# A change to a kernel

A Trainium2 kernel in raw Bass. Each change is traced through the code before it is run; then its result is given, and at the end why.

## The inputs

From the reference program:

~~~python
kernel_name = 'mk_flamingo_gated_d2_seqx_r8_ea58e5'
~~~

The reference program's inputs, by name, type and shape:

~~~text
x: float32 [64, 64, 256]
ctx_2048: float32 [64, 64, 256]
g_xattn: float32 [2]
g_ffn: float32 [2]
L0_xattn_gamma: float32 []
L0_ffn_w1: float32 [1024, 256]
L0_ffn_w2: float32 [256, 1024]
L1_xattn_decay: float32 []
L1_xattn_W_in: float32 [256, 256]
L1_xattn_b_in: float32 [256]
L1_xattn_W_out: float32 [256, 256]
L1_xattn_b_out: float32 [256]
L1_xattn_gamma: float32 [256]
L1_xattn_beta: float32 [256]
L1_ffn_Wg: float32 [8, 256]
L1_ffn_W1: float32 [896, 256]
L1_ffn_W2: float32 [256, 896]
L1_ffn_W3: float32 [896, 256]
L1_ffn_A1: float32 [8, 32, 256]
L1_ffn_B1: float32 [8, 896, 32]
L1_ffn_A2: float32 [8, 32, 896]
L1_ffn_B2: float32 [8, 256, 32]
L1_ffn_A3: float32 [8, 32, 256]
L1_ffn_B3: float32 [8, 896, 32]
~~~

## The kernel

This version passes the check below. Parts that the changes do not touch are left out, as marked.

~~~python
from contextlib import ExitStack
import concourse.bass as bass
from concourse import mybir
ALU = mybir.AluOpType
ACT = mybir.ActivationFunctionType
AX = mybir.AxisListType
BF16 = mybir.dt.bfloat16
F32 = mybir.dt.float32
U32 = mybir.dt.uint32
P = 128
NB, S, D = 64, 64, 256
TILES = NB * S // P
# ... lines 13 to 27 left out
def at_least(eng, sem, value):
    if value > 0:
        eng.wait_ge(sem, value)
# ... lines 31 to 36 left out
def attention(nc, t, ctx):
    with ExitStack():
        sem = t["att"]
        def sb(name, shape, dt=F32):
            return ctx.enter_context(nc.sbuf_tensor(name, shape, dt))
# ... lines 42 to 92 left out
        def sync(sp):
# ... lines 94 to 97 left out
            def load_values(j):
                at_least(sp, sem("v_copied"), 2 * j)
# ... lines 100 to 108 left out
            def load_pack(T):
                u, s = T % 2, T % SLOTS
                sp.wait_ge(sem(f"parts_out{u}"), 32 * (T // 2 + 1))
                at_least(sp, sem("s2_head"), PER_TILE * (T - SLOTS + 1))
# ... lines 113 to 126 left out
            def store_pv(j):
# ... lines 128 to 134 left out
                at_least(sp, sem("inverse"), j - 1)
# ... lines 136 to 145 left out
            def load_ratio(j):
                u = j % 2
                sp.wait_ge(sem(f"pv_out{u}"), 32 * (j // 2 + 1))
                at_least(sp, sem("x_done"), j)
# ... lines 150 to 187 left out
        def gpsimd(pool):
# ... lines 189 to 206 left out
            def rate(T):
                u = T % 2
                pool.wait_ge(sem("mean_var"), T + 1)
                at_least(pool, sem("z"), T - 1)
# ... lines 211 to 222 left out
            def split_maxima(T):
                flat = neg_max[:, T % 2, :, :, :].rearrange("p b h m -> p b (h m)")
                pool.wait_ge(sem("max_done"), HEADS * (T + 1))
                at_least(pool, sem("neg_turned"), T)
                nc.gpsimd.tensor_copy(neg_parts[:, :, 0, :], flat).then_inc(sem("neg_parts"), 1)
                pool.wait_ge(sem("neg_parts"), 2 * T + 1)
                nc.gpsimd.tensor_tensor(neg_parts[:, :, 1, :], flat, neg_parts[:, :, 0, :], ALU.subtract
                                        ).then_inc(sem("neg_parts"), 1)
            def copy_values(T):
# ... lines 232 to 234 left out
                at_least(pool, sem("pv_done"), 4 * (T - 1))
# ... lines 236 to 275 left out
        def scalar(act):
            def normalize(T):
                act.wait_ge(sem("rate"), 3 * T + 3)
                rows_in(act, T)
                at_least(act, sem("parts"), 2 * T)
                nc.scalar.activation(z[:, :], x[:, T, :], ACT.Identity, scale=rstd[:, T % 2, 1:2], bias=rstd[:, T % 2, 2:3]
                                     ).then_inc(sem("z"), 1)
            def copy_maxima(T):
# ... lines 284 to 286 left out
                if T == TOTALS:
                    nc.scalar.copy(t["total"][:, :], s2[:, place_of_maxima[T] % 3, 480:482]).then_inc(prep("total"), 1)
                bank = s2[0:64, place_of_maxima[T] % 3, 0:64].bitcast(BF16)
                nc.scalar.copy(neg_rows[:, T % 2, :], bank).then_inc(sem("neg_rows"), 1)
            def copy_pv(U):
# ... lines 292 to 297 left out
                nc.scalar.copy(pv_sb[:, j % 2, u, T % 2, :], pv[:, u, :]).then_inc(sem("pv_sb"), 1)
# ... lines 299 to 307 left out
            for i in range(HEADS_ALL):
                m, at = divmod(i, PER_TILE)
                act.wait_ge(sem("s2_head"), i + 1)
                if i % 4 == 0:
                    at_least(act, sem("pv_done"), i // 4 - PROBS // 4 + 1)
# ... lines 313 to 324 left out
        def vector(dve):
            def statistics(T):
                rows_in(dve, T)
                at_least(dve, sem("mean_var"), T)
                nc.vector.bn_stats(stat6[:, :], x[:, T, :]).then_inc(sem("stats"), 1)
                dve.wait_ge(sem("stats"), T + 1)
                at_least(dve, sem("rate"), 3 * (T - 1))
# ... lines 332 to 351 left out
            for n in range(HEADS_ALL // 2):
# ... lines 353 to 355 left out
                if p == 0:
                    at_least(dve, sem("neg_parts"), 2 * T - 2)
# ... lines 358 to 367 left out
                    nc.vector.tensor_reduce(t["part"][:, j:j + 1], t["nat"][("w1", "w2")[j]][:, :, :], AX.XY, ALU.add,
                                            apply_absolute_value=True).then_inc(prep("wsum"), 1)
            return invert
        def tensor(pe):
            pe.wait_ge(sem("identb"), 1)
            def step(i):
                j, r = i + LEAD, None
                if j < HEADS_ALL:
# ... lines 376 to 380 left out
                    if b1 == 0:
                        at_least(pe, sem("max_done"), n - 1)
# ... lines 383 to 387 left out
                        pe.wait_ge(sem(f"neg_in{T % 2}"), 32 * (T // 2 + 1))
                    wait_for_place(pe, r)
                for k in range(2):
                    if i >= 0:
                        last = nc.tensor.matmul(s2[:, r % 3, k * D:(k + 1) * D], second[rows2, 1, k * P:(k + 1) * P],
                                                second[rows2, 0, :], start=True, stop=True)
                        if k == 1:
                            last.then_inc(sem("s2_head"), 1)
                    if j < HEADS_ALL:
                        last = nc.tensor.matmul(s1[:, 2 * (n % 2) + b1, k * D:(k + 1) * D],
                                                first[rows1, 0, k * P:(k + 1) * P], first[rows1, 1, :], start=True, stop=True)
                        if b1 == k == 1:
                            last.then_inc(sem("s1_done"), 1)
            def turn_maxima(T):
                pe.wait_ge(sem("neg_parts"), 2 * T + 2)
                wait_for_place(pe, place_of_maxima[T])
                if T == TOTALS:
                    pe.wait_ge(prep("wsum"), 2)
                    for j in range(2):
                        nc.tensor.matmul(s2[:, place_of_maxima[T] % 3, 480 + j:481 + j], t["ones"][:, :], t["part"][:, j:j + 1],
                                         start=True, stop=True)
                nc.tensor.transpose(s2[0:64, place_of_maxima[T] % 3, 0:64].bitcast(BF16),
                                    neg_parts[:, :, :, :].rearrange("p b i c -> p (b i c)"), identb[:, :]
                                    ).then_inc(sem("neg_turned"), 1)
            def values(k, a):
                T, q = divmod(k, 4)
                u, g = divmod(q, 2)
                if a == 0:
                    pe.wait_ge(sem("exp_done"), 4 * k + 4)
                    if q == 0:
                        pe.wait_ge(sem("v_copied"), T + 1)
                    if g == 0:
                        at_least(pe, sem("pv_sb"), 2 * T + u)
                for e in range(2):
                    for b in range(2):
                        h, j = 4 * e + 2 * g + u, 2 * b + e
                        last = nc.tensor.matmul(pv[32 * j:32 * j + 32, u, :], vT[:, T % 2, a, b, h, :],
                                                probs[:, (4 * k + 2 * e + b) % PROBS, a, :],
                                                start=(g == a == 0), stop=(g == a == 1), skip_group_check=True)
                if a == 1:
                    last.then_inc(sem("pv_done"), 1)
            def heads(start, end):
                for i in range(start, end):
                    if i < HEADS_ALL:
                        step(i)
                    if (i + 19) % PER_TILE == 0 and 0 <= (i + 19) // PER_TILE < TILES:
                        turn_maxima((i + 19) // PER_TILE)
                    for g, a, after in ((0, 0, 7), (0, 1, 9), (1, 0, 10), (1, 1, 12)):
                        U, off = divmod(i - after, 8)
                        if off == 0 and 0 <= U < FOURS // 2:
                            values(2 * U + g, a)
            return heads
        return {"sync": sync, "gpsimd": gpsimd, "scalar": scalar, "vector": vector, "tensor": tensor}
CT = 4
CHUNKS = TILES // CT
N = CT * P
# ... lines 444 to 450 stand in the diff
    "a_ps": 4, "a_hi": 4, "a_lo": 4, "a_masked": 8, "f0": 7, "fd": 7, "silu": 14, "gated": 14, "weighted": 14,
    "mixed": 7, "g1_hi": 7, "gc_hi": 7, "g1_lo": 7, "gc_lo": 7, "p_ps": 4, "p_read": 4, "m_hi": 2, "m_lo": 2,
    "dve_main": 2, "down": 4, "out_sb": 4, "stored": 16,
}
def tokens(nc, t, ctx):
    with ExitStack():
        sem, att, prep = t["tok"], t["att"], t["prep"]
        nat = t["nat"]
        def sb(name, shape, dt=F32):
            return ctx.enter_context(nc.sbuf_tensor(name, shape, dt))
        def need(eng, name, c, k):
            at_least(eng, sem(name), c * PER[name] + k)
        xres, identb, ident = t["x"], t["identb"], t["ident"]
        st6 = sb("st6", [P, CT, 6])
        mv = sb("mv", [P, CT, 2])
        sm = sb("sm", [P, 17, CT])
        powers = sb("exponents", [P, 3, CT])
        d4 = sb("d4", [P, CT, D])
        xq = sb("xq", [P, CT, D], BF16)
        xqT = sb("xqT", [P, 2, N], BF16)
# ... lines 471 to 477 stand in the diff
        y4 = d4
        xT_hi, xT_lo, mask, rw_rows = t["xT_hi"], t["xT_lo"], t["mask"], t["rw_rows"]
        logits = sb("logits", [P, CT, E])
        top = sb("top", [P, CT, 8])
        top_i = sb("top_i", [P, CT, 8], U32)
        top_f = sb("top_f", [P, CT, 2])
        experts = sb("experts", [P, CT, E])
        onehot = sb("onehot", [P, CT, E])
        rw = sb("rw", [P, CT, 2])
        rw_rest = sb("rw_rest", [P, CT, 2])
        gpack = sb("gpack", [P, CT, 32], BF16)
        gT = sb("gT", [32, N], BF16)
        sel = sb("sel", [32, 6, P], BF16)
        sel_ones = y2[0:32, 0, :].bitcast(BF16).rearrange("p (a b) -> p a b", b=P)
        taken = [0]
        def main(size):
            taken[0] += size
            return t["main"][:, taken[0] - size:taken[0]]
        def halves(n):
            return main(n * N // 2).bitcast(BF16).rearrange("p (a b) -> p a b", b=N)
        a_hi, a_lo = halves(4), halves(4)
        am = main(4 * 2 * 2 * N // 2).bitcast(BF16).rearrange("p (q s b n) -> p q s b n", q=4, s=2, b=2)
        sil, gated, w0, w1, wc = (main(2 * N).rearrange("p (a b) -> p a b", b=N) for _ in range(5))
        g1_hi, g1_lo, gc_hi, gc_lo = (halves(FT) for _ in range(4))
        pm = [sil[:, 0, :], sil[:, 1, :], gated[:, 0, :]]
        m_hi, m_lo = a_hi, a_lo
        out_sb = wc[:, :, :].rearrange("p a (b d) -> p (a b) d", d=D)
        X, Y = t["bank"][:, 0:4, :], t["bank"][:, 4:8, :]
        Y0b = Y[:, 0, :].bitcast(BF16)
        Y3b = Y[:, 3, :].bitcast(BF16)
        BANKS = (2, 3, 0, 1)
        SCALES = (10, 16)
        ORDER = [(0, 0)] + [o for f in range(1, FT) for o in ((f, 0), (f - 1, 1))] + [(FT - 1, 1)]
        AT = {o: n for n, o in enumerate(ORDER)}
        def xrow(c, j):
            return xres[:, c * CT + j, :]
        def xchunk(c):
            return xres[:, c * CT:(c + 1) * CT, :].rearrange("p a l -> p (a l)")
        def xchunk4(c):
            return xres[:, c * CT:(c + 1) * CT, :]
        def flat(ap):
            return ap.rearrange("p a b -> p (a b)")
        SPLIT = ("W1", "A1", "A3", "W3", "B1", "B3", "B2", "W2", "A2")
        wide, ones, tmp = (t[n] for n in ("wide", "ones", "tmp"))
        kvs, kvsT, uT, bcol, brow = (t[n] for n in ("z", "kvsT", "uT", "bcol", "brow"))
        SUMMARIES = ((t["rest"], 8), (t["summ"], NB))
        KVS, S_OUT = (X[:, 1, 0:D], X[:, 2, 0:D]), (X[:, 1, D:2 * D], X[:, 2, D:2 * D])
        def kvsT_out(k, m):
            return X[:, 0, 128 * k + 64 * m:128 * k + 64 * m + SUMMARIES[k][1]]
        def u_out(k, m):
            return X[:, 0, 256 + 128 * k + 64 * m:256 + 128 * k + 64 * m + SUMMARIES[k][1]]
        def constants(pool):
            consts = sem("consts")
            nc.gpsimd.memset(sel_ones[:, :, :], 1.0).then_inc(consts, 1)
            nc.gpsimd.memset(gpack[:, :, :], 0.0).then_inc(consts, 1)
            nc.gpsimd.iota(top_i[:, :, :], pattern=[[0, CT], [1, E]], base=0, channel_multiplier=0).then_inc(consts, 1)
# ... lines 534 to 553 left out
                count[0] += 1
                ins.then_inc(prep("decay"), 1)
                dve.wait_ge(prep("decay"), count[0])
            V.memset(t["ones"][:, :], 1.0).then_inc(prep("ones"), 1)
            link(V.memset(t["unit"][:, :], 1.0))
            link(V.memset(wide[:, :], 0.0))
            dve.wait_ge(att("expd"), 1)
            link(V.tensor_scalar(tmp[:, 1:2], t["expd"][:, :], 1.0, None, ALU.add))
            link(V.reciprocal(tmp[:, 2:3], tmp[:, 1:2]))
            link(V.tensor_scalar(t["decays"][:, :], t["unit"][:, :], tmp[:, 2:3], None, ALU.mult))
            link(V.tensor_tensor_scan(t["decays"][:, :], t["decays"][:, :], t["unit"][:, :], 0.0, ALU.mult, ALU.add))
            link(V.tensor_reduce(tmp[:, 3:4], t["decays"][:, :], AX.X, ALU.add))
            link(V.tensor_scalar(tmp[:, 4:5], tmp[:, 3:4], 1.0 / S, None, ALU.mult))
            dve.wait_ge(prep("in_last"), 16)
            for b in range(2):
                link(V.tensor_tensor(powers[:, b, :], powers[:, b, :], t["decays"][:, :], ALU.mult))
            link(V.tensor_reduce(tmp[:, 5:7], powers[:, :, :], AX.X, ALU.add))
            V.tensor_scalar(wide[:, 62:64], tmp[:, 5:7], 1.0 / S, None, ALU.mult).then_inc(prep("wide"), 1)
        t["decayed"] = decayed
        heads_of = attention(nc, t, ctx)
        block = ctx.enter_context(nc.Block())
        def run(step):
            for c in range(CHUNKS - 2):
                step(c, c + 1, c + 2)
            step(CHUNKS - 2, CHUNKS - 1, None)
            step(CHUNKS - 1, None, None)
        @block.sync
        def _(sp):
            store_inverse, load_ratio, store_pv = heads_of["sync"](sp)
            def load(n):
                sp.dma_start(nat[n][:, :, :], t[n + "_dram"]).then_inc(prep("in_" + n), 16)
            def store_summaries(k, first, end):
                sp.wait_ge(prep("summ"), k + 1)
                sp.dma_start(t["summ_dram"][first:end], SUMMARIES[k][0][first:end, :].unsqueeze(1).to_broadcast(
                    [end - first, HEADS, D])).then_inc(prep("summ_out"), 16)
            def summaries(e):
                need(sp, "hq", e, CT)
                for j in range(CT):
                    src = t["summ_dram"][(e * CT + j) * 2:(e * CT + j) * 2 + 2, :, :].rearrange("b h l -> (b h) l")
                    sp.dma_start(summ[:, j, :], src.unsqueeze(0).to_broadcast([DH, 2 * HEADS, D])).then_inc(sem("summ_in"), 16)
            LAST = TILES // 2 - 1
            sp.wait_ge(prep("ternary"), 2)
            for n in ("W1", "W3", "A1"):
                load(n)
            store_inverse(LAST - 1)
            load_ratio(LAST - 1)
            sp.wait_ge(att("pv_done"), HEADS_ALL // 4)
            for n in ("A3", "B1", "B3"):
                load(n)
            store_pv(LAST)
            store_summaries(0, 0, 8)
            sp.wait_ge(prep("summ_out"), 16)
            summaries(0)
            sp.wait_ge(prep("kvs"), 2)
            load("W2")
            load("A2")
            store_inverse(LAST)
# ... lines 611 to 618 stand in the diff
                    sp.dma_start(t["out_dram"][:, c * CT:(c + 1) * CT, :], out_sb[:, :, :]).then_inc(sem("stored"), 16)
                else:
                    for j in range(CT):
                        need(sp, "out_sb", c, j + 1)
                        sp.dma_start(t["out_dram"][:, c * CT + j, :], out_sb[:, j, :]).then_inc(sem("stored"), 16)
            run(step)
            sp.wait_ge(sem("stored"), 16 * (CHUNKS - 1 + CT))
        @block.gpsimd
        def _(pool):
            gain, add, copy_values = heads_of["gpsimd"](pool)
            def rstd(c, mv_name, name, k, count="pool_pre", shift=False):
                need(pool, mv_name, c, 1)
                nc.gpsimd.tensor_scalar(sm[:, 1, :], mv[:, :, 1], EPS, 1.0, ALU.add, ALU.mult).then_inc(sem(count), 1)
                if shift:
                    nc.gpsimd.tensor_scalar(sm[:, 2, :], mv[:, :, 0], -1.0, 1.0, ALU.mult, ALU.mult).then_inc(sem(count), 1)
                    k += 1
                need(pool, count, c, k)
                nc.gpsimd.tensor_tensor(sm[:, 0, :], sm[:, 1, :], powers[:, 0, :], ALU.pow
                                        ).then_inc(sem(count if shift else name), 1)
                if shift:
                    need(pool, count, c, k + 1)
                    nc.gpsimd.tensor_tensor(sm[:, 1, :], sm[:, 2, :], sm[:, 0, :], ALU.mult).then_inc(sem(name), 1)
            def weigh(c, o):
                f, slot = ORDER[o]
                need(pool, "gated", c, o + 1)
                if slot == 0:
                    need(pool, "mixed", c, max(f - 1, 0))
                    nc.gpsimd.tensor_tensor(w0[:, f % 2, :], gated[:, o % 2, :], rw_rows[:, 0, :], ALU.mult
                                            ).then_inc(sem("weighted"), 1)
                else:
                    need(pool, "g1_lo", c, max(f - 1, 0))
                    nc.gpsimd.tensor_tensor(w1[:, f % 2, :], gated[:, o % 2, :], rw_rows[:, 1, :], ALU.mult
                                            ).then_inc(sem("weighted"), 1)
                    need(pool, "weighted", c, o + 1)
                    need(pool, "gc_lo", c, max(f - 1, 0))
                    if f == 0:
                        need(pool, "stored", c, 0)
                    nc.gpsimd.tensor_tensor(wc[:, f % 2, :], w0[:, f % 2, :], w1[:, f % 2, :], ALU.add
                                            ).then_inc(sem("mixed"), 1)
            def begin_rate(c):
                need(pool, "mv1", c, 1)
                nc.gpsimd.tensor_tensor(sm[:, 2, :], mv[:, :, 1], powers[:, 1, :], ALU.pow).then_inc(sem("pool_begin"), 1)
                need(pool, "pool_begin", c, 1)
                rstd(c, "mv1", "pow1", 2, "pool_begin")
            def begin_rounded(c):
                need(pool, "q_in", c, 1)
                need(pool, "xqT_ps", c, 0)
                nc.gpsimd.tensor_scalar(flat(xq[:, :, :]), flat(d4[:, :, :]), -ROUND, 1.0, ALU.add, ALU.mult
# ... lines 667 to 673 stand in the diff
                if c is not None:
                    need(pool, "spread", c, 6)
                    if c == 0:
                        add(TILES // 2 - 1)
                    weigh(c, 0)
                for s in range(1, FT):
                    if e is not None and s <= 4:
                        hidden_rounded(e, s - 1)
                    if e is not None and s == 5:
                        need(pool, "ssq", e, 4)
                        nc.gpsimd.tensor_tensor(sm[:, 9, :], sm[:, 8, :], powers[:, 1, :], ALU.pow
                                                ).then_inc(sem("norm2"), 1)
                    if c is not None:
                        weigh(c, 2 * s - 1)
                    if g is not None and s == 4:
                        begin_rate(g)
                    if e is not None and s == FT - 1:
                        rstd(e, "mv2", "rstd2", 1, shift=True)
                    if c is not None:
                        weigh(c, 2 * s)
                    if g is not None and s == 5:
                        begin_rounded(g)
                if c is not None:
                    weigh(c, 2 * FT - 1)
                if e is not None:
                    rstd(e, "mv3", "rstd3", 4)
                    rstd(e, "mv4", "rstd4", 5, shift=True)
                    need(pool, "gap", e, 1)
                    nc.gpsimd.tensor_tensor(sm[:, 12, :], powers[:, 2, :], sm[:, 11, :], ALU.pow).then_inc(sem("exp_gap"), 1)
            LAST = TILES // 2 - 1
            begin_rate(0)
            gain(LAST - 2)
            copy_values(TILES - 1)
            begin_rounded(0)
            begin_rate(1)
            add(LAST - 2)
            begin_rounded(1)
            gain(LAST - 1)
            for j in range(CT):
                hidden_rounded(0, j)
            need(pool, "ssq", 0, 4)
            nc.gpsimd.tensor_tensor(sm[:, 9, :], sm[:, 8, :], powers[:, 1, :], ALU.pow).then_inc(sem("norm2"), 1)
            add(LAST - 1)
            rstd(0, "mv2", "rstd2", 1, shift=True)
            gain(LAST)
            rstd(0, "mv3", "rstd3", 4)
            rstd(0, "mv4", "rstd4", 5, shift=True)
            need(pool, "gap", 0, 1)
            nc.gpsimd.tensor_tensor(sm[:, 12, :], powers[:, 2, :], sm[:, 11, :], ALU.pow).then_inc(sem("exp_gap"), 1)
            run(step)
        @block.scalar
        def _(act):
            copy_pv = heads_of["scalar"](act)
            def silu(c, o):
                f, slot = ORDER[o]
                need(act, "fd" if slot else "f0", c, f + 1)
                need(act, "gated", c, o - 1)
                if o == 0:
                    need(act, "m_lo", c, 0)
                nc.scalar.activation(sil[:, o % 2, :], X[:, 2 * (f % 2), :], ACT.Silu).then_inc(sem("silu"), 1)
            def high(c, f):
                if c == f == 0:
                    act.wait_ge(prep("lo"), len(SPLIT))
                need(act, "weighted", c, AT[f, 1] + 1)
                need(act, "p_ps", c, 0)
                nc.scalar.copy(g1_hi[:, f, :], w1[:, f % 2, :]).then_inc(sem("g1_hi"), 1)
                need(act, "mixed", c, f + 1)
                need(act, "down", c, 0)
                nc.scalar.copy(gc_hi[:, f, :], wc[:, f % 2, :]).then_inc(sem("gc_hi"), 1)
            def a_high(c, q):
                need(act, "a_ps", c, q + 1)
                if q == 0:
                    need(act, "a_masked", c, 0)
                    need(act, "down", c, 0)
                nc.scalar.copy(a_hi[:, q, :], X[:, q, :]).then_inc(sem("a_hi"), 1)
            def spread(c):
                need(act, "m_lo", c, 0)
                need(act, "mixed", c, 0)
                for v in range(6):
                    need(act, "spread_ps", c, v + 1)
                    dst = mask[:, v, :] if v < 4 else rw_rows[:, v - 4, :]
                    nc.scalar.copy(dst, Y[:, 2 + v % 2, :]).then_inc(sem("spread"), 1)
            def x_turned(c):
                need(act, "xqT_ps", c, 1)
                need(act, "hp", c, 0)
                nc.scalar.copy(flat(xqT[:, :, :]), Y0b).then_inc(sem("xqT"), 1)
            def hidden(c, j):
                need(act, "hp", c, j + 1)
                need(act, "hq", c, j - 1)
                if j == 0:
                    need(act, "logits_ps", c, 0)
                    need(act, "x_lo", c, 0)
                if j == 1:
                    need(act, "ys", c, 0)
                need(act, "ssq", c, j)
                nc.scalar.activation(h[:, j % 2, :], flat(Y[:, 1:3, :]), ACT.Gelu, scale=sm[:, SCALES[c % 2], j:j + 1]
                                     ).then_inc(sem("gelu"), 1)
                need(act, "gelu", c, j + 1)
                nc.scalar.activation(junk[:, :], h[:, j % 2, :], ACT.Square, accum_out=sm[:, 8, j:j + 1]
# ... lines 773 to 780 stand in the diff
                need(act, "xq", c, 0)
                for j in range(CT):
                    last = nc.scalar.activation(d4[:, j, :], xrow(c, j), ACT.Identity, scale=1.0, bias=sm[:, 7, j:j + 1])
                last.then_inc(sem("centered"), 1)
            def normed(c, rate, name):
                need(act, rate, c, 1)
                for j in range(CT):
                    last = nc.scalar.activation(y4[:, j, :], xrow(c, j), ACT.Identity, scale=sm[:, 0, j:j + 1],
                                                bias=sm[:, 1, j:j + 1])
                last.then_inc(sem(name), 1)
            def z_turned(c):
                need(act, "zT", c, 1)
                need(act, "hq", c, CT - 1)
                nc.scalar.copy(flat(xTf[:, :, :]), flat(Y[:, 1:3, :])).then_inc(sem("xTf"), 1)
                need(act, "xTf", c, 1)
                nc.scalar.copy(flat(xT_hi[:, :, :]), flat(xTf[:, :, :])).then_inc(sem("x_hi"), 1)
            def split(*names):
                for n in names:
                    if n == "B2":
                        act.wait_ge(prep("early"), 16 * len(t["early"]))
                    else:
                        act.wait_ge(prep("in_" + n), 16)
                    if n == "W2":
                        act.wait_ge(att("x_done"), TILES // 2)
                    nc.scalar.copy(t[n + "_hi"], nat[n][:, :, :]).then_inc(prep("hi"), 1)
            def step(c, e, g):
                if c > 0:
                    for q in range(4):
                        a_high(c, q)
                if e is not None:
                    x_turned(e)
                if c == 0:
                    split("W2", "A2")
                if c is not None:
                    silu(c, 0)
                for s in range(1, FT):
                    if e is not None and s <= 4:
# ... lines 818 to 825 stand in the diff
                            high(c, s - 2)
                    if g is not None and s == 4:
                        center(g)
                if e is not None:
                    need(act, "xq", min(e + 1, CHUNKS - 1), 1)
                    normed(e, "rstd2", "xm")
                if c is not None:
                    silu(c, 2 * FT - 1)
                    high(c, FT - 2)
                    high(c, FT - 1)
                if e is not None:
                    normed(e, "rstd4", "z")
                    z_turned(e)
                    spread(e)
            hidden(0, 0)
            copy_pv(2 * TILES - 1)
            for j in range(1, CT):
                hidden(0, j)
                hidden_turned(0, j - 1)
            hidden_turned(0, CT - 1)
            split("W1", "A1", "A3", "W3", "B1", "B3", "B2")
            need(act, "xq", 1, 1)
            normed(0, "rstd2", "xm")
            normed(0, "rstd4", "z")
            z_turned(0)
            act.wait_ge(prep("lo"), SPLIT.index("W3") + 1)
            for q in range(4):
                a_high(0, q)
            spread(0)
            run(step)
        @block.vector
        def _(dve):
            invert = heads_of["vector"](dve)
            links = {}
            def link(ins, c, name="dve_pre"):
                links[name] = links.get(name, 0) % PER[name] + 1
                ins.then_inc(sem(name), 1)
                need(dve, name, c, links[name])
            def small(dst, c, op, *args, name="dve_pre", **kw):
                link(op(sm[:, dst, :], *args, **kw), c, name)
            def stats(rows, c, name, count="dve_pre"):
                for j in range(CT):
                    last = nc.vector.bn_stats(st6[:, j, :], rows(j))
                link(last, c, count)
                for j in range(CT):
                    last = nc.vector.bn_aggr(mv[:, j, :], st6[:, j, :])
                last.then_inc(sem(name), 1)
                need(dve, name, c, 1)
            def gate(c, o):
                f, slot = ORDER[o]
                need(dve, "silu", c, o + 1)
                need(dve, "weighted", c, o - 1)
                nc.vector.tensor_tensor(gated[:, o % 2, :], sil[:, o % 2, :], X[:, 2 * (f % 2) + 1, :], ALU.mult
                                        ).then_inc(sem("gated"), 1)
            def low(c, f):
                need(dve, "g1_hi", c, f + 1)
                nc.vector.tensor_tensor(g1_lo[:, f, :], w1[:, f % 2, :], g1_hi[:, f, :], ALU.subtract).then_inc(sem("g1_lo"), 1)
# ... lines 883 to 948 left out
            def hidden_scaled(c, j):
                if j == 0:
                    need(dve, "norm2", c, 0)
# ... lines 952 to 956 left out
                V.tensor_scalar(h[:, j % 2, :], h[:, j % 2, :], sm[:, 15, j:j + 1], ROUND, ALU.mult, ALU.add).then_inc(sem("hr"), 1)
            def y_out(c, j):
                need(dve, "y", c, j + 1)
                V.tensor_copy(y2[:, j, :], Y[:, 0, 0:D]).then_inc(sem("y2"), 1)
            def first_factors(c):
                need(dve, "norm2", c, 1)
# ... lines 963 to 968 left out
            def add_first(c):
                need(dve, "y2", c, 4)
                for j in range(CT):
                    last = V.scalar_tensor_tensor(out=xrow(c, j), in0=y2[:, j, :], scalar=sm[:, 4, j:j + 1],
                                                  in1=xrow(c, j), op0=ALU.mult, op1=ALU.add)
                link(last, c)
            def plus_beta(c):
                V.tensor_tensor(y2[:, :, :], xchunk4(c), t["beta"][:, :].unsqueeze(1).to_broadcast([P, CT, D]), ALU.add
                                ).then_inc(sem("xb"), 1)
            def plus_summary(c):
                need(dve, "xm", c, 1)
                need(dve, "summ_in", c, 16 * CT)
                V.tensor_tensor(flat(y4[:, :, :]), flat(y4[:, :, :]), flat(summ[:, :, :]), ALU.add).then_inc(sem("ys"), 1)
                need(dve, "ys", c, 1)
            def add_block(c):
# ... lines 984 to 989 left out
                for j in range(CT):
                    last = V.scalar_tensor_tensor(out=xrow(c, j), in0=y4[:, j, :], scalar=sm[:, 0, j:j + 1],
                                                  in1=y2[:, j, :], op0=ALU.mult, op1=ALU.add)
# ... lines 993 to 995 left out
            def x_low(c):
                need(dve, "x_hi", c, 1)
                V.tensor_tensor(flat(xT_lo[:, :, :]), flat(xTf[:, :, :]), flat(xT_hi[:, :, :]), ALU.subtract
                                ).then_inc(sem("x_lo"), 1)
            def top_two(c):
                need(dve, "logits_ps", c, 1)
                V.tensor_copy(flat(logits[:, :, :]), Y[:, 0, 0:CT * E]).then_inc(sem("logits"), 1)
# ... lines 1003 to 1048 left out
            def x_turned(c):
                need(dve, "xqT_ps", c, 1)
                V.tensor_copy(flat(xqT[:, :, :]), Y0b).then_inc(sem("xqT"), 1)
# ... lines 1052 to 1083 left out
            ternary(1, "w2", t["mean2"], t["w2T"])
# ... lines 1085 to 1108 left out
            stats(lambda j: xrow(0, j), 0, "mv2")
# ... lines 1110 to 1127 left out
            def step(c, e, g):
# ... lines 1129 to 1134 left out
                for s in range(1, FT):
# ... lines 1136 to 1149 left out
                    if e is not None and s == FT - 1:
                        stats(lambda j: xrow(e, j), e, "mv2")
# ... lines 1152 to 1185 left out
        def _(pe):
            heads = heads_of["tensor"](pe)
            mm = nc.tensor.matmul
            PARTS = ((0, 0), (1, 0), (0, 1))
            def products(out, pairs, start, stop):
                n = len(pairs) * 3
                for i, (lhs, rhs) in enumerate(pairs):
                    for k, (a, b) in enumerate(PARTS):
                        last = mm(out, lhs[a], rhs[b], start=start and i == k == 0, stop=stop and 3 * i + k == n - 1,
# ... lines 1195 to 1223 left out
                for w in range(2):
                    need(pe, ("silu", "gated")[w], c, AT[f, 0] + 1)
                    for k in range(2):
                        last = lora(w, k, f, 1, X[:, 2 * (f % 2) + w, :], k == 1)
                last.then_inc(sem("fd"), 1)
            def down(c, j):
                need(pe, "p_read", c, j + 1)
                js = slice(j * P, (j + 1) * P)
                products(X[:, BANKS[j], 0:D], [((gc_hi[:, f, js], gc_lo[:, f, js]),
                                                (t["W2_hi"][:, f, :], t["W2_lo"][:, f, :])) for f in range(FT)],
                         True, False)
            def down_lora(c, j):
                need(pe, "m_lo", c, 2)
                js = slice(j * P, (j + 1) * P)
                products(X[:, BANKS[j], 0:D], [((m_hi[:, k, js], m_lo[:, k, js]),
                                                (t["B2_hi"][:, k, :], t["B2_lo"][:, k, :])) for k in range(2)],
                         False, True).then_inc(sem("down"), 1)
            def a_products(c, qs=range(4)):
                need(pe, "x_lo", c, 1)
                need(pe, "x_hi", c, 1)
                for q in qs:
                    need(pe, "out_sb", c, -1 if q == 0 else 0)
                    wt, es = ("A1", "A3")[q // 2], slice(q % 2 * P, (q % 2 + 1) * P)
                    products(X[:, q, :], [((t[wt + "_hi"][:, k, es], t[wt + "_lo"][:, k, es]),
                                           (xT_hi[:, k, :], xT_lo[:, k, :])) for k in range(2)], True, True
                             ).then_inc(sem("a_ps"), 1)
            def back(c, q, fs):
                if q < 2:
                    need(pe, "gated", c, AT[FT - 2, 1] + 1)
                else:
                    need(pe, "gated", c, 2 * FT)
                es = slice(q // 2 * P, (q // 2 + 1) * P)
                hi, lo = (g1_hi, g1_lo) if q % 2 else (gc_hi, gc_lo)
                for f in fs:
                    if q < 2:
                        need(pe, "g1_lo" if q % 2 else "gc_lo", c, f + 1)
                    last = products(X[:, BANKS[q], :], [((t["A2_hi"][:, f, es], t["A2_lo"][:, f, es]),
                                                         (hi[:, f, :], lo[:, f, :]))], f == 0, f == FT - 1)
                if f == FT - 1:
                    last.then_inc(sem("p_ps"), 1)
            def up(c, j):
                if j == 0:
                    need(pe, "xqT", c, 1)
                    need(pe, "xTf", c, 0)
                    need(pe, "spread", c, 0)
                need(pe, "gelu", c, j)
                for n in range(2):
                    for k in range(2):
                        last = mm(Y[:, 1 + n, :], xqT[:, k, j * P:(j + 1) * P], t["w1T"][:, k, n * 512:(n + 1) * 512],
                                  start=(k == 0), stop=(k == 1))
                last.then_inc(sem("hp"), 1)
            def turn_hidden(c, j):
                need(pe, "hq", c, j + 1)
                need(pe, "hqT", c, j)
                if j == 0:
                    need(pe, "spread", c, 0)
                for n in range(8):
# ... lines 1281 to 1290 stand in the diff
                need(pe, "gT", c, 0)
                for k in range(2):
                    for j in range(CT):
                        last = nc.tensor.transpose(Y0b[:, (k * CT + j) * P:(k * CT + j + 1) * P],
                                                   xq[:, j, k * P:(k + 1) * P], identb[:, :])
                last.then_inc(sem("xqT_ps"), 1)
            def turn_z(c):
                need(pe, "z", c, 1)
                need(pe, "gelu", c, 4)
                for k in range(2):
                    for j in range(CT):
                        last = nc.tensor.transpose(Y[:, 1 + k, j * P:(j + 1) * P], y4[:, j, k * P:(k + 1) * P], ident[:, :])
                last.then_inc(sem("zT"), 1)
            def route(c):
                need(pe, "xTf", c, 1)
                need(pe, "y2", c, 4)
                for j in range(CT):
                    for k in range(2):
                        last = mm(Y[:, 0, j * E:(j + 1) * E], xTf[:, k, j * P:(j + 1) * P], t["WgT"][:, k, :],
                                  start=(k == 0), stop=(k == 1), skip_group_check=True)
                last.then_inc(sem("logits_ps"), 1)
            def turn_routing(c):
                need(pe, "routing", c, 1)
                need(pe, "logits", c, 1)
                for j in range(CT):
                    last = nc.tensor.transpose(Y0b[0:32, j * P:(j + 1) * P], gpack[:, j, :], identb[:, :])
# ... lines 1317 to 1323 stand in the diff
                        need(pe, "spread", c, v - 1)
                    mm(Y[:, 2 + v % 2, :], sel[:, v, :], gT[:, :], start=True, stop=True).then_inc(sem("spread_ps"), 1)
            def step(c, e, g):
                if c > 0:
                    a_products(c)
                if e is not None:
                    turn_xq(e)
                if c is not None:
                    first(c, 0)
                if e is not None:
                    up(e, 0)
# ... lines 1335 to 1342 stand in the diff
                        up(e, s)
                    if e is not None and 2 <= s <= 5:
                        second_product(e, s - 2)
                if c is not None:
                    second(c, FT - 1)
                    if c == 0:
                        pe.wait_ge(prep("lo"), len(SPLIT))
                    for fs in (range(FT - 2), (FT - 2,), (FT - 1,)):
                        for q in range(3):
                            back(c, q, fs)
                    back(c, 3, range(FT))
                down(c, 0)
                if e is not None:
                    turn_z(e)
                down(c, 1)
                if e is not None:
                    route(e)
                    down(c, 2)
                    down(c, 3)
                    turn_routing(e)
                else:
                    down_lora(c, 0)
                    down(c, 2)
                    down_lora(c, 1)
                    down(c, 3)
                    down_lora(c, 2)
                    down_lora(c, 3)
                if e is not None:
                    for k in range(3):
                        down_lora(c, k)
                        spread(e, (2 * k, 2 * k + 1))
                    down_lora(c, 3)
            def position_sums(k, tiles):
                n = SUMMARIES[k][1]
                for i in tiles:
                    last = mm(KVS[k][0:n, :], wide[:, 62 - 2 * i:62 + n - 2 * i], t["ctx"][:, i, :],
                              start=(i == 4 * k), stop=(i == (3, TILES - 1)[k]), skip_group_check=True)
                if i == (3, TILES - 1)[k]:
                    last.then_inc(prep("kvs"), 1)
            def sums_turned(k):
                n = SUMMARIES[k][1]
                pe.wait_ge(prep("kvs_sb"), k + 1)
                for m in range(2):
                    last = nc.tensor.transpose(kvsT_out(k, m), kvs[0:n, m * P:(m + 1) * P], ident[0:n, 0:n])
                last.then_inc(prep("kvsT"), 1)
            def sums_in(k):
                n = SUMMARIES[k][1]
                pe.wait_ge(prep("kvsT_sb"), k + 1)
                pe.wait_ge(prep("in_linear"), 32)
                for m in range(2):
                    for i in range(2):
                        last = mm(u_out(k, m), t["Win"][:, i, m * P:(m + 1) * P], kvsT[:, i, 0:n], start=(i == 0),
                                  stop=(i == 1), skip_group_check=True)
                last.then_inc(prep("u"), 1)
            def sums_out(k):
                n = SUMMARIES[k][1]
                pe.wait_ge(prep("u_sb"), k + 1)
                for i in range(2):
                    mm(S_OUT[k][0:n, :], uT[:, i, 0:n], t["Wout"][:, i, :], start=(i == 0), stop=False, skip_group_check=True)
                mm(S_OUT[k][0:n, :], ones[0:1, 0:n], brow[:, :], start=False, stop=True, skip_group_check=True
# ... lines 1403 to 1415 left out
            turn_hidden(0, 0)
# ... lines 1417 to 1420 left out
            turn_hidden(0, 1)
            up(0, 3)
            second_product(0, 1)
            turn_hidden(0, 2)
            sums_out(0)
            second_product(0, 2)
            turn_hidden(0, 3)
# ... lines 1428 to 1444 left out
def program(nc, a, out):
    with ExitStack() as ctx:
        def sb(name, shape, dt=F32):
            return ctx.enter_context(nc.sbuf_tensor(name, shape, dt))
# ... lines 1449 to 1452 left out
        t["bank"] = ctx.enter_context(nc.psum_tensor("bank", [P, 8, 512], F32))
# ... lines 1454 to 1456 left out
        shapes = [{"ternary_hi": ("w1T", (2, F1)), "ternary_lo": ("w2T", (F1 // P, D))}.get(n, (n, dims)) for n, dims in shapes]
# ... lines 1458 to 1529 left out
    last = _np.zeros((P, 2, S), _np.float32)
# ... lines 1531 to 1567 left out
~~~

## The check

Each version is built for the chip and then run in the instruction-level simulator with its race detector on. The run must end, and the outputs must be finite and agree with the reference within bounds. A version can fail by a data race, a semaphore race, a deadlock, NaN or inf, wrong values, a read of memory that it has not written, or a refusal by the build. The simulator fills memory that was never written with NaN and refuses most reads of bytes that still belong to an earlier tile.

## Change 1, to the kernel above

~~~diff
--- before.py
+++ after.py
@@ -444,7 +444,7 @@
 TINY = EPS * 1e-12 / 32.0
 PER = {
     "dve_pre": 35, "dve_begin": 12, "neg_mean": 1, "centered": 1, "mv1": 1, "pow1": 1, "q_in": 1, "xq": 1, "xqT_ps": 1, "xqT": 1, "hp": 4, "gelu": 4, "ssq": 4,
-    "absmax": 4, "hr": 4, "hq": 4, "hqT_ps": 4, "hqT": 4, "y": 4, "y2": 4, "norm2": 1, "pool_pre": 7, "pool_begin": 2, "mv2": 1,
+    "absmax": 4, "hr": 4, "hq": 4, "hqT_ps": 4, "hqT": 4, "hq_turned": 16 * CT, "y": 4, "y2": 4, "norm2": 1, "pool_pre": 7, "pool_begin": 2, "mv2": 1,
     "rstd2": 1, "xm": 1, "ys": 1, "mv3": 1, "rstd3": 1, "xb": 1, "x3": 1, "mv4": 1, "rstd4": 1, "z": 1,
     "zT": 1, "xTf": 1, "x_hi": 1, "x_lo": 1, "logits_ps": 1, "logits": 1, "gap": 1, "exp_gap": 1, "routing": 1,
     "gT_ps": 1, "gT": 1, "spread_ps": 6, "spread": 6, "summ_in": 16 * CT,
@@ -471,7 +471,7 @@
         h = sb("h", [P, 2, F1])
         junk = sb("junk", [P, F1], BF16)
         hq = sb("hq", [P, 2, F1], BF16)
-        hqT = sb("hqT", [P, 8, P], BF16)
+        hqT = sb("hqT", [P, 2, 8, P], BF16)
         y2 = sb("y2", [P, CT, D])
         xTf = h[:, 0, :].rearrange("p (a b) -> p a b", b=N)
         summ = h[:, 1, :].rearrange("p (a b) -> p a b", b=D)
@@ -611,8 +611,14 @@
             load_ratio(LAST)
             store_summaries(1, 8, NB)
             sp.wait_ge(prep("summ_out"), 32)
+            def hidden_turned(e):
+                for j in range(CT):
+                    need(sp, "hq", e, j + 1)
+                    need(sp, "y", e, j - 1)
+                    sp.dma_start(hqT[:, j % 2, :, :], hq[:, j % 2, :], transpose=True).then_inc(sem("hq_turned"), 16)
             def step(c, e, g):
                 if e is not None:
+                    hidden_turned(e)
                     summaries(e)
                 if e is not None:
                     need(sp, "out_sb", c, CT)
@@ -667,7 +673,10 @@
                                         ).then_inc(sem("xq"), 1)
             def hidden_rounded(c, j):
                 need(pool, "hr", c, j + 1)
-                need(pool, "hqT_ps", c, j - 1)
+                if c == 0 or (c == 1 and j < 2):
+                    at_least(pool, sem("hqT_ps"), min(c * CT + j - 1, CT))
+                if c > 0:
+                    at_least(pool, sem("hq_turned"), 16 * ((c - 1) * CT + j - 1))
                 nc.gpsimd.tensor_scalar(hq[:, j % 2, :], h[:, j % 2, :], -ROUND, 1.0, ALU.add, ALU.mult
                                         ).then_inc(sem("hq"), 1)
             def step(c, e, g):
@@ -773,8 +782,8 @@
                                      ).then_inc(sem("ssq"), 1)
             def hidden_turned(c, j):
                 need(act, "hqT_ps", c, j + 1)
-                need(act, "y", c, j)
-                nc.scalar.copy(flat(hqT[:, :, :]), Y3b).then_inc(sem("hqT"), 1)
+                need(act, "y", c, j - 1)
+                nc.scalar.copy(flat(hqT[:, j % 2, :, :]), Y3b).then_inc(sem("hqT"), 1)
             def center(c):
                 need(act, "neg_mean", c, 1)
                 need(act, "zT", c, -1)
@@ -818,8 +827,6 @@
                         hidden(e, s - 1)
                     if c is not None:
                         silu(c, 2 * s - 1)
-                    if e is not None and 2 <= s <= 5:
-                        hidden_turned(e, s - 2)
                     if c is not None:
                         silu(c, 2 * s)
                         if s >= 2:
@@ -1281,10 +1288,13 @@
                     last = nc.tensor.transpose(Y3b[:, n * P:(n + 1) * P], hq[:, j % 2, n * P:(n + 1) * P], identb[:, :])
                 last.then_inc(sem("hqT_ps"), 1)
             def second_product(c, j):
-                need(pe, "hqT", c, j + 1)
+                if c == 0:
+                    need(pe, "hqT", c, j + 1)
+                else:
+                    need(pe, "hq_turned", c - 1, j + 1)
                 need(pe, "xqT" if j == 0 else "y2", c, max(j, 1))
                 for n in range(8):
-                    last = mm(Y[:, 0, 0:D], hqT[:, n, :], t["w2T"][:, n, :], start=(n == 0), stop=(n == 7))
+                    last = mm(Y[:, 0, 0:D], hqT[:, j % 2, n, :], t["w2T"][:, n, :], start=(n == 0), stop=(n == 7))
                 last.then_inc(sem("y"), 1)
             def turn_xq(c):
                 need(pe, "xq", c, 1)
@@ -1317,7 +1327,8 @@
                 last.then_inc(sem("gT_ps"), 1)
             def spread(c, vs):
                 need(pe, "gT", c, 1)
-                need(pe, "hqT", c, 4)
+                if c == 0:
+                    need(pe, "hqT", c, 4)
                 need(pe, "xTf", c, 1)
                 for v in vs:
                     if v >= 2:
@@ -1335,8 +1346,6 @@
                 for s in range(1, FT):
                     if c is not None:
                         first(c, s)
-                    if e is not None and 2 <= s <= 5:
-                        turn_hidden(e, s - 2)
                     if c is not None:
                         second(c, s - 1)
                     if e is not None and s <= 3:
~~~

### Trace

1. The diff, in order.
   - `PER` gains `"hq_turned": 16 * CT`, which is 64 per chunk.
   - `hqT` goes from [P, 8, P] to [P, 2, 8, P] BF16, 2 KiB more per partition.
   - SP gains `hidden_turned(e)`: four transposing DMAs from `hq[:, j % 2, :]` into `hqT[:, j % 2]`, each adding 16 to `hq_turned`.
   - Pool's `hidden_rounded` swaps its `hqT_ps` wait for waits on `hqT_ps` or `hq_turned`.
   - ACT's `hidden_turned` uses slot j % 2 and waits one `y` less. Its call in `step` goes.
   - PE's `second_product` waits on `hq_turned` when c > 0 and reads slot j % 2.
   - PE's `spread` keeps its `hqT` wait only for c == 0. `turn_hidden` leaves PE's `step`.

2. Operands of the new DMA. It is issued from SP with a 2-byte dtype, 128 partitions, SBUF source and SBUF destination. The Trainium skill's DMA page requires HWDGE, a 2-byte dtype, a partition count that is a multiple of 16, and an SBUF destination, and all four hold. A source of 128 by 1024 yields 8 blocks of 128 by 128, and the destination view is [128, 8, 128], with `hqT[p, n, token] = hq[token, n*128+p]`. That is the layout the PE transpose gave. No other transposing DMA is printed, so stream exclusivity is not in doubt here.

3. Chunk 0. The prologue still runs `turn_hidden(0, j)`, the ACT copies and `second_product(0, j)`. ACT copy j waits for `y` ≥ j-1, so product j-2, the last reader of slot j % 2, is done. Copy 2 waits for `y` ≥ 1 and copy 3 for `y` ≥ 2. Both slots are protected. PE's `need(pe, "hqT", 0, j+1)` orders each read after its copy. This chunk closes.

4. Handover to chunk 1. Does a DMA overwrite `hqT` while chunk 0 still reads it? For e=1, j=0 the wait is `y` ≥ 4-1 = 3, so product (0,2) on slot 0 is done. For j=1 it is `y` ≥ 4, so product (0,3) on slot 1 is done. For j=2 it is 5 and for j=3 it is 6. Writes after reads are covered.

5. Reuse of `hq` by Pool. For c=1, j=0 the wait is `hqT_ps` ≥ 3, and for j=1 it is ≥ 4. For j=2 it is `hq_turned` ≥ 16*(0+1) = 16, and for j=3 it is 32. For c=2, j=0 it is 48, and for j=1 it is 64. These values fit a count of 16 per DMA, provided that each threshold identifies one completed DMA.

6. Do they identify it? SP's issue conditions for e=1 are: DMA 0 waits `hq` ≥ 5 and `y` ≥ 3; DMA 1 waits `hq` ≥ 6 and `y` ≥ 4. Pool rounds j=0 and j=1 without any `hq_turned` wait above 0, and `y` ≥ 4 is a chunk 0 event. Nothing makes SP wait for DMA 0 to complete before issuing DMA 1. Both can be in flight on the one semaphore `hq_turned`.

7. The skill's DMA page says that one DMA's increment of 16 is made of separate engine completions. Two DMAs in flight on one semaphore can therefore meet a threshold together before the first has landed, and the same queue does not order completions. Pool's wait for 16 can be met by a mixture of DMA 0 and DMA 1. The four `summ_in` DMAs also overlap, but `plus_summary` waits for all 16 * CT, where no mixture is ambiguous. Elsewhere, `parts_out{u}`, `pv_out{u}` and `neg_in{T % 2}` are divided by parity, which keeps neighbours on separate semaphores. `hq_turned` has no such division.

8. PE's waits on the same semaphore: `need(pe, "hq_turned", c - 1, j + 1)` expands to (c-1)*64 + j+1. For c=1 the values are 1, 2, 3, 4. For c=2 they are 65 to 68. Completion of DMA j would require (c-1)*64 + 16*(j+1), so 16, 32, 48, 64 for c=1. The factor 16 is absent. For j=0, a first increment from either DMA 0 or DMA 1 meets threshold 1. For j=1, DMA 0's full 16 meets threshold 2 with no statement about DMA 1.

9. Does another edge restore the order for PE? `second_product(1, 1)` also waits `y2` ≥ 5, which means product (1,0) was copied out. That says nothing about DMA 1 having landed. Same for j=2: `y2` ≥ 6 does follow product (1,1), whose threshold was 2. No printed path leads from completion of DMA j to the matmuls reading slot j % 2, so the read is also unordered with the DMA write. This is a second consequence of the same thresholds.

10. Progress. SP reaches `hidden_turned(1)` at the start of `step(0, 1, 2)`, and `hq` for j=0 and 1 needs no DMA. Pool's j=2 needs DMA 0, which is already issued. SP's j=3 needs `y` ≥ 6, which products (1,0) and (1,1) give. For e=2 SP first stores chunk 0's output; that work precedes PE's and Pool's chunk 2 waits. No cycle appears.

11. The removed blocks. Without `turn_hidden` in `step`, bank `Y[:, 3]` has no transpose writer after chunk 0, so `spread` no longer needs the `hqT` wait for c > 0. `hqT` and `hqT_ps` stay at 4, and the largest remaining waits on them are 4. No wait on them is stranded.

12. Weighing. The layout, the buffer reuse and progress hold. The fault is in the semaphore `hq_turned`: overlapping transposes share it, intermediate thresholds of 1, 2 and 16 are taken from it, and different DMAs' increments can meet them. The first such wait is PE's threshold of 1 in chunk 1, before its matmul read. The forecast is a semaphore race, with the unordered read of `hqT` as the close alternative report.

Verdict before the run: it fails with a semaphore race (chance of passing: 4 in 100).

### Result

The version failed with a semaphore race.

~~~text
SemaphoreRace: PE (I-14085) waits for semaphore $154 tok_hq_turned >= 1, which can be met part-way through SP (I-782) (incremented it to 16): on hardware the wait may pass before all of it has landed.
~~~

## Trying a fix

Steps 6 to 8 found this: `second_product(1, 0)` is the PE wait for 1, and SP's first transpose brings `tok_hq_turned` to 16. A repair must supply whole multiples of 16 and one semaphore per slot; correcting the threshold alone leaves neighbouring DMAs' increments mixed, including under Pool's waits.

~~~diff
--- before.py
+++ after.py
@@ -445,5 +445,5 @@
 PER = {
     "dve_pre": 35, "dve_begin": 12, "neg_mean": 1, "centered": 1, "mv1": 1, "pow1": 1, "q_in": 1, "xq": 1, "xqT_ps": 1, "xqT": 1, "hp": 4, "gelu": 4, "ssq": 4,
-    "absmax": 4, "hr": 4, "hq": 4, "hqT_ps": 4, "hqT": 4, "hq_turned": 16 * CT, "y": 4, "y2": 4, "norm2": 1, "pool_pre": 7, "pool_begin": 2, "mv2": 1,
+    "absmax": 4, "hr": 4, "hq": 4, "hqT_ps": 4, "hqT": 4, "hq_turned0": 8 * CT, "hq_turned1": 8 * CT, "y": 4, "y2": 4, "norm2": 1, "pool_pre": 7, "pool_begin": 2, "mv2": 1,
     "rstd2": 1, "xm": 1, "ys": 1, "mv3": 1, "rstd3": 1, "xb": 1, "x3": 1, "mv4": 1, "rstd4": 1, "z": 1,
     "zT": 1, "xTf": 1, "x_hi": 1, "x_lo": 1, "logits_ps": 1, "logits": 1, "gap": 1, "exp_gap": 1, "routing": 1,
@@ -616,5 +616,5 @@
                     need(sp, "hq", e, j + 1)
                     need(sp, "y", e, j - 1)
-                    sp.dma_start(hqT[:, j % 2, :, :], hq[:, j % 2, :], transpose=True).then_inc(sem("hq_turned"), 16)
+                    sp.dma_start(hqT[:, j % 2, :, :], hq[:, j % 2, :], transpose=True).then_inc(sem(f"hq_turned{j % 2}"), 16)
             def step(c, e, g):
                 if e is not None:
@@ -677,5 +677,5 @@
                     at_least(pool, sem("hqT_ps"), min(c * CT + j - 1, CT))
                 if c > 0:
-                    at_least(pool, sem("hq_turned"), 16 * ((c - 1) * CT + j - 1))
+                    need(pool, f"hq_turned{j % 2}", c - 1, 16 * (j // 2))
                 nc.gpsimd.tensor_scalar(hq[:, j % 2, :], h[:, j % 2, :], -ROUND, 1.0, ALU.add, ALU.mult
                                         ).then_inc(sem("hq"), 1)
@@ -1292,5 +1292,5 @@
                     need(pe, "hqT", c, j + 1)
                 else:
-                    need(pe, "hq_turned", c - 1, j + 1)
+                    need(pe, f"hq_turned{j % 2}", c - 1, 16 * (j // 2 + 1))
                 need(pe, "xqT" if j == 0 else "y2", c, max(j, 1))
                 for n in range(8):
~~~

PE now waits for 16 and 32 per slot in chunk 1, then 48 and 64. Pool waits for the previous transpose of a slot before it refills `hq`, and SP waits for that `hq`, so increments on one semaphore never overlap. One more semaphore is needed. The remaining risks are the transposed layout, not yet proved by values, and left-out waits on `hqT` or `hqT_ps`; neither seems likely to decide it. Chance of passing: 80 in 100.

The patched version passed the check.

The run confirms the layout, the progress and the four hunks together; none was tested alone, and the patched version was not run on a chip. It cures the fault: PE now waits for whole multiples of 16, and each semaphore has at most one transpose in flight. The demand made before the run for one semaphore per slot was too strict: with multiples of 16, a single semaphore would also do if SP waited for each transpose to complete before it issued the next (not run), but then transposes could not overlap. Transposes of different slots may still overlap, so no part of the change is given up beyond one more semaphore. The risk about left-out waits on `hqT` or `hqT_ps` did not show. No printed line shows another place to mend.

## Why change 1 failed

The Trainium skill's DMA page supplies the rule: a DMA's increment is the sum of separate engine completions, and only the full 16 means that the data landed. Before the change `hqT` was filled by an ACT copy, which adds one when it completes, so a threshold of `j + 1` named one finished copy. By that rule a chip would be harmed too: the matmul may read `hqT` before the transpose lands (not run).

The trace in hindsight. The forecast was right. Step 8 decided it, computing 1, 2, 3, 4 where completion of the four transposes stands at 16, 32, 48, 64. Step 7 rightly adds the shared semaphore, a second fault that the patched version does not have; no run tested it by itself. Step 2's words "No other transposing DMA is printed" are true, but its conclusion that stream exclusivity is not in doubt rested partly on left-out lines, such as those of the attention `scalar` and `gpsimd`; transposes issued from SP would belong to the same stream. The patched version keeps the same transposes, so the simulator accepts their operands, the layout and the progress argued in step 10; it settles nothing about the chip.

To carry over. When an engine copy becomes a DMA, recompute each wait on its completion in units of 16, and check that every increment of that semaphore which a wait does not count is ordered after that wait or after the increments that it counts.
